# A change to a kernel

A Trainium2 kernel in raw Bass. Each change is traced through the code before it is run; then its result is given, and at the end why.

## The inputs

From the reference program:

~~~python
kernel_name = 'mk_gnn_resnorm_d1_gnn_r64_a62aba'
_drawn_inputs = setup_inputs
def setup_inputs(seed: int=0):
    np.random.seed(seed)
    _w = jnp.asarray
    def _rec_inputs():
        import jax
        import jax.numpy as jnp
        _gk = jax.random.key(seed)
        x = -0.0003713 + 1 * jax.random.normal(jax.random.fold_in(_gk, 1), (100000, 128), jnp.float32)
        src = jax.random.randint(jax.random.fold_in(_gk, 2), (50000,), 0, 100000, jnp.int32)
        dst = jnp.minimum((100000 * jax.random.uniform(jax.random.fold_in(_gk, 3), (50000,)) ** 2.0).astype(jnp.int32), 99999)
        _o = jnp.argsort(dst, stable=True)
        src = src[_o]
        dst = dst[_o]
        edge_attr_64 = 0.000155561 + 1.00019 * jax.random.normal(jax.random.fold_in(_gk, 11), (50000, 64), jnp.float32)
        return (x, src, dst, edge_attr_64)
    x, src, dst, edge_attr_64 = _rec_inputs()
    def _L0_gnn_setup():
        import jax, jax.numpy as jnp
        import numpy as np
        N, E, D, ED = (100000, 9375, 128, 64)
        RMS_EPS = 1.1920929e-07
        DEG_POWER = 0.5
        key = jax.random.key(seed)
        ks = jax.random.split(key, 12)
        s = 0.05
        return {'x': jax.random.normal(ks[0], (N, D), jnp.float32), 'edge_index': jax.random.randint(ks[1], (2, E), 0, N, jnp.int32), 'edge_attr': jax.random.normal(ks[2], (E, ED), jnp.float32), 'W1n': jax.random.normal(ks[3], (D, D), jnp.float32) * s, 'b1n': jnp.zeros((D,), jnp.float32), 'W2n': jax.random.normal(ks[4], (D, D), jnp.float32) * s, 'b2n': jnp.zeros((D,), jnp.float32), 'W1e': jax.random.normal(ks[5], (ED, D), jnp.float32) * s, 'b1e': jnp.zeros((D,), jnp.float32), 'W2e': jax.random.normal(ks[6], (D, D), jnp.float32) * s, 'b2e': jnp.zeros((D,), jnp.float32), 'gin_eps': jnp.float32(0.0), 'rms_w': jnp.ones((D,), jnp.float32)}
    _L0_gnn_all = _L0_gnn_setup()
    _L0_gnn_in = {k: v for k, v in _L0_gnn_all.items() if k in ('W1n', 'b1n', 'W2n', 'b2n', 'W1e', 'b1e', 'W2e', 'b2e', 'gin_eps', 'rms_w')}
    del _L0_gnn_all
    return {'x': x, 'src': src, 'dst': dst, 'edge_attr_64': edge_attr_64, 'L0_gnn_W1n': _L0_gnn_in['W1n'], 'L0_gnn_b1n': _L0_gnn_in['b1n'], 'L0_gnn_W2n': _L0_gnn_in['W2n'], 'L0_gnn_b2n': _L0_gnn_in['b2n'], 'L0_gnn_W1e': _L0_gnn_in['W1e'], 'L0_gnn_b1e': _L0_gnn_in['b1e'], 'L0_gnn_W2e': _L0_gnn_in['W2e'], 'L0_gnn_b2e': _L0_gnn_in['b2e'], 'L0_gnn_gin_eps': _L0_gnn_in['gin_eps'], 'L0_gnn_rms_w': _L0_gnn_in['rms_w']}
def setup_inputs(seed=0):
    import zlib
    import numpy as np
    out = dict(_drawn_inputs(seed))
    spreads = {'L0_gnn_b1n': (0.0, 0.413),
     'L0_gnn_b2n': (0.0, 0.1),
     'L0_gnn_b1e': (0.0, 2.0),
     'L0_gnn_b2e': (0.0, 2.0),
     'L0_gnn_rms_w': (1.0, 0.2)}
    factors = {'edge_attr_64': 6.833, 'L0_gnn_W1e': 6.826, 'L0_gnn_W2e': 5.415}
    for name, (base, spread) in spreads.items():
        noise = np.random.default_rng([zlib.crc32(name.encode()), seed]).standard_normal(out[name].shape)
        drawn = base * np.exp(spread * noise) if base else spread * noise
        out[name] = jnp.asarray(drawn.astype(out[name].dtype))
    for name, factor in factors.items():
        out[name] = (out[name] * factor).astype(out[name].dtype)
    return out
~~~

## The kernel

This version passes the check below. Parts that the changes do not touch are left out, as marked.

~~~python
import concourse.bass as bass
from concourse import mybir
from contextlib import ExitStack
class Count:
    def __init__(self, i, per, base, first=1, last=2):
        self.i, self.per, self.base, self.first, self.last = i, per, base, first, last
    def __add__(self, k):
        return Count(self.i, self.per, self.base + k, self.first, self.last)
    def __sub__(self, k):
        return Count(self.i, self.per, self.base - k, self.first, self.last)
    def __mul__(self, k):
        return Count(self.i, self.per * k, self.base * k, self.first, self.last)
# ... lines 13 to 21 left out
def build(nc, x, src, dst, edge_attr, W1n, b1n, W2n, b2n, W1e, b1e, W2e, b2e, gin_eps, rms_w, out):
    f32 = mybir.dt.float32
    bf16 = mybir.dt.bfloat16
    f16 = mybir.dt.float16
    i32 = mybir.dt.int32
    ALU = mybir.AluOpType
    ACT = mybir.ActivationFunctionType
    P = 128
    N, D = x.shape
    E, ED = edge_attr.shape
    RMS_EPS = 1.1920929e-07
    EPS_FLOOR = 1e-12
    LN_EPS = 1e-05
    TB = 4
    W = TB * P
    G = 7
    T = -(-E // (P * G * 2 * TB)) * G * 2 * TB
    TG = T // G
    SEG = P * TG
    BATCHES = T // TB
    GB = TG // TB
# ... lines 43 to 54 left out
    assert TG % CHUNK == 0 and T % CHUNK == 0
    DR = 4
    JOIN_STEP = 5
    JOIN_AT = 8
# ... lines 59 to 66 stand in the diff
    HIGHS = -(-N // KEYS)
# ... lines 68 to 74 stand in the diff
    BN = 16
    SPB = BN // TB
    BROWS = BN * P
    BLOCKS = -(-N // BROWS)
    LASTC = (N - (BLOCKS - 1) * BROWS) // P
    assert 0 < LASTC < BN and NREM
# ... lines 81 to 92 left out
    with ExitStack() as ctx:
        def sb(name, shape, dt=f32):
            return ctx.enter_context(nc.sbuf_tensor(name, shape, dt))
        def sem(name):
            return ctx.enter_context(nc.semaphore(name))
        def sems(name, n):
            return [sem(f"{name}{i}") for i in range(n)]
        ident = sb("ident", [P, P])
        iota_i = sb("iota_i", [P, HIGH], i32)
        iota_h = sb("iota_h", [P, HIGH], f16)
        key_i = sb("key_i", [P, KCH], i32)
        key_no = sb("key_no", [P, KCH])
        iota_x = sb("iota_x", [P, COLS], f16)
# ... lines 106 to 108 left out
        w1n = sb("w1n", [D, D])
# ... lines 110 to 113 left out
        eps1 = sb("eps1", [P, 1])
        eps_abs = sb("eps_abs", [P, 1])
        eps_sign = sb("eps_sign", [P, 1])
        eps_inv = sb("eps_inv", [P, 1])
        rms_eps = sb("rms_eps", [P, 1])
        ln_eps = sb("ln_eps", [P, 1])
        bias_r = sb("bias_r", [3, 2, D])
        bias_p = sb("bias_p", [3, 3, 2, D], bf16)
        bias = sb("bias", [P, 2, TB, D], bf16)
        sca_i = sb("sca_i", [P, T], i32)
        fin_i = sb("fin_i", [P, G], i32)
        same = sb("same", [P, G, P])
        joined = sb("joined", [P, G, D])
        thr_i = sb("thr_i", [1, BLOCKS], i32)
        counting = ctx.enter_context(ExitStack())
        def sb(name, shape, dt=f32):
            return counting.enter_context(nc.sbuf_tensor(name, shape, dt))
        hi_i = sb("hi_i", [P, T], i32)
# ... lines 132 to 139 stand in the diff
            return listing.enter_context(nc.sbuf_tensor(name, shape, dt))
        temps = [sb(name, [P, T]) for name in ("gidx", "far", "sca_f", "eqn", "new", "fst", "start", "left", "keep")]
        gidx, far, sca_f, eqn, new, fst, start, left, keep = temps
        listing.close()
        def sb(name, shape, dt=f32):
            return ctx.enter_context(nc.sbuf_tensor(name, shape, dt))
        staged = sb("staged", [P, STAGES, CHUNK, D])
        persistent, early = ctx, ctx.enter_context(ExitStack())
        def sb(name, shape, dt=f32):
            return early.enter_context(nc.sbuf_tensor(name, shape, dt))
        xs = sb("xs", [P, XS, TB, D])
        zeros = sb("zeros", [P, BN, D])
# ... lines 152 to 157 stand in the diff
        high_b = sb("high_b", [BATCHES, W], f16)
        low_m = sb("low_m", [P, P])
        up_m = sb("up_m", [P, P])
        segs = sb("segs", [P, 6, G])
        fin_no_i = sb("fin_no_i", [P, 1], i32)
        fin_no = sb("fin_no", [P, 1])
        flags = sb("flags", [P, 2, G])
        fin_f = sb("fin_f", [P, G])
        block_i = sb("block_i", [1, BLOCKS], i32)
        block_f = sb("block_f", [1, BLOCKS])
        thr_f = sb("thr_f", [1, BLOCKS])
        tops_i = sb("tops_i", [1, G - 1], i32)
        tops_f = sb("tops_f", [1, G - 1])
        src_x = sb("src_x", [P, T], i32)
        src_top = sb("src_top", [P, T])
        cont = sb("cont", [P, T])
        length = sb("length", [P, T])
        deg = sb("deg", [P, DR, TB])
        root = sb("root", [P, 2, TB])
        ds = sb("ds", [P, 2, TB])
# ... lines 178 to 191 stand in the diff
        cand_i = sb("cand_i", [P, CANDS], i32)
        cand_part_i = sb("cand_part_i", [P, 2, CANDS], i32)
        cand_key = sb("cand_key", [P, CANDS])
        cand_new = sb("cand_new", [P, CANDS])
        cand_own = sb("cand_own", [P, CANDS])
        cand_len = sb("cand_len", [P, CANDS])
        cand_len_i = sb("cand_len_i", [P, CANDS], i32)
        cand_low_i = sb("cand_low_i", [P, CANDS], i32)
        summing.close()
        def sb(name, shape, dt=f32):
            return early.enter_context(nc.sbuf_tensor(name, shape, dt))
# ... lines 203 to 209 left out
        def sb(name, shape, dt=f32):
            return persistent.enter_context(nc.sbuf_tensor(name, shape, dt))
# ... lines 212 to 233 left out
        ps = [ctx.enter_context(nc.psum_tensor(f"bank{i}", [P, 512], f32)) for i in range(8)]
# ... lines 235 to 238 left out
        dst_in = sem("dst_in")
        tops_in = sem("tops_in")
        thr_ready = sem("thr_ready")
        ea_padded = sem("ea_padded")
        wts_in = sem("wts_in")
        bias_in = sem("bias_in")
        consts = sem("consts")
# ... lines 246 to 248 left out
        dchain = sem("dchain")
        bias_ready = sem("bias_ready")
        iota_set = sem("iota_set")
        dst_set = sem("dst_set")
        dst_cols = sem("dst_cols")
        src_parts = sem("src_parts")
        src_cols = sem("src_cols")
        high_turned = sem("high_turned")
        high_ready = sem("high_ready")
        high_out = sem("high_out")
        high_hot = sem("high_hot")
        steps_ready = sem("steps_ready")
        counted = sem("counted")
        cnt_ready = sem("cnt_ready")
        cnt_turned = sem("cnt_turned")
        digits_ready = sem("digits_ready")
        cand_in = sem("cand_in")
        cand_found = sem("cand_found")
        cand_summed = sem("cand_summed")
        ends_ready = sem("ends_ready")
        ends_turned = sem("ends_turned")
        eps_ready = sem("eps_ready")
        lists_ready = sem("lists_ready")
# ... lines 272 to 329 left out
        def at(n):
            return n.value() if isinstance(n, Count) else n
        def need(eng, s, value):
            if isinstance(value, Count):
                assert value.per * value.first + value.base > 0
            if not (isinstance(value, int) and value <= 0):
                eng.wait_ge(s, at(value))
        def apart(eng, passed):
            eng.sem_inc(passed, 1)
        def run(eng, total, unroll, step, tail=0, peel=0):
            rounds = total // unroll - peel
            for n in range(unroll):
                step(n, n % unroll)
            with eng.Fori(1, rounds) as i:
                for u in range(unroll):
                    step(Count(i, unroll, u, 1, rounds), u)
            for n in range(rounds * unroll, total + tail):
                step(n, n % unroll)
        def run_nodes(eng, step, tail, begin=0):
# ... lines 349 to 386 left out
        ZERO_DMAS = ZERO_TILES + 2
        WEIGHTS = 8
        COUNTS = ((0, 1), (6, 7))
# ... lines 390 to 396 stand in the diff
            return 1 if q * 2 >= GB else 3 if pair_rows(q) else 2
        def ea_loaded(b):
            q = b // 2
            return 16 * sum(ea_dmas(k) for k in range(q % ER, q + 1, ER))
        ag_zero = agg_d[0:NPP * P, :].rearrange("(p i) d -> p i d", p=P)
        def block_rows(t, B):
            lo, w = (N - BROWS * (B + 1), BN) if B < BLOCKS - 1 else (NREM, LASTC)
# ... lines 404 to 410 left out
        def _(sp):
            def src_rows(lo, hi, s, n, landed):
                sp.dma_start(src_x[lo:hi, s * TG:s * TG + n],
                             bass.AP(src.tensor, (G - 1 - s) * SEG + lo * TG, [[TG, hi - lo], [1, n]])).then_inc(landed, 16)
# ... lines 415 to 640 left out
        def _(act):
            def dst_rows(lo, hi, s, first, n):
                act.dma_start(dst_x[lo:hi, s, first:first + n],
                              bass.AP(dst.tensor, (G - 1 - s) * SEG + lo * TG + first - 1, [[TG, hi - lo], [1, n]])
                              ).then_inc(dst_in, 16)
# ... lines 646 to 652 left out
            act.wait_ge(consts, 4)
            act.activation(iota_h[:, :], iota_i[:, :], ACT.Copy).then_inc(iota_set, 1)
            act.wait_ge(src_parts, 1)
            act.activation(src_key[:, :], src_key_i[:, :], ACT.Copy).then_inc(src_cols, 1)
# ... lines 657 to 673 stand in the diff
                act.activation(eaT[:, u % 2, :], ps[2][0:ED, :], ACT.Copy).then_inc(eaT_ready, 1)
            def edge_step(b):
                m, r = b - 3, (b - 3) % 2
                if 0 <= m < BATCHES:
                    act.wait_ge(root_ready, m + 1)
                    need(act, weighed, m - 1)
                    act.activation(ds[:, r, :], root[:, r, :], ACT.Copy, scale=eps_inv[:, 0:1]).then_inc(ds_ready, 1)
                if b < BATCHES:
                    act.wait_ge(h_done, b + 1)
                    need(act, m_done, b - 1)
                    act.activation(he[:, b % 2, :], ps[3][:, :], ACT.Relu, bias=b1e_c[:, 0:1]).then_inc(h_ready, 1)
# ... lines 685 to 713 left out
            def node_step(n, u):
# ... lines 715 to 745 left out
                for m, w in scaled_steps(n, u, 20, 16):
                    v, B, o, h = w % ZR, m // SPB, (w // SPB) % OR, (w % SPB) * TB
                    share = 3 if solo(m) else 1 if not isinstance(B, int) or B < SPLIT else 2 if B < BLOCKS - 2 else 1 if B < BLOCKS - 1 else 2 if m < STEPS - 1 else 0
                    act.wait_ge(offset_ready, at(B + 1))
                    if h == 0:
                        need(act, out_sent[o], B // OR * 16)
                    for j in range(TB - share, TB):
                        last = act.activation(on[:, o, h + j, :], z[:, v, j, :], ACT.Identity,
                                              bias=offset[:, v // SPB, h + j:h + j + 1],
# ... lines 755 to 761 left out
        def _(dve):
            done = [0]
            def link(ins):
                done[0] += 1
                ins.then_inc(dchain, 1)
                dve.wait_ge(dchain, done[0])
            dve.memset(dst_x[:, :, :], NO_NODE).then_inc(dst_padded, 1)
            dve.memset(zeros[:, :, :], 0.0).then_inc(zero_set, 1)
            dve.memset(ea[ROWS:P, :, :, :], 0.0).then_inc(ea_padded, 1)
            dve.memset(rms_eps[:, :], RMS_EPS)
            link(dve.memset(ln_eps[:, :], LN_EPS * RMS_EPS))
# ... lines 773 to 781 stand in the diff
            dve.tensor_scalar(src_key_i[:, :], src_x[:, :], KEYS - 1, None, ALU.bitwise_and)
# ... lines 783 to 815 stand in the diff
                dve.wait_ge(highq_in[0], 16)
                for c in range(KCH):
# ... lines 818 to 929 stand in the diff
                    need(dve, root_ready, b - DR + 1)
                if j == TB // 2:
                    dve.wait_ge(second_counted, b + 1)
                return dve.scalar_tensor_tensor(picked[:, j, :], iota_x[:, :], src_top[:, b * TB + j:b * TB + j + 1],
                                                count_bank(b, j), ALU.is_equal, ALU.mult,
                                                accum_out=deg[:, b % DR, j:j + 1])
            def floor_degrees(b):
                dve.wait_ge(deg_picked, b + 1)
                dve.scalar_tensor_tensor(deg[:, b % DR, :], deg[:, b % DR, :], 1.0, length[:, b * TB:(b + 1) * TB],
                                         ALU.max, ALU.mult).then_inc(deg_floored, 1)
            def invert_degrees(b):
                dve.wait_ge(deg_floored, b + 1)
                dve.reciprocal(deg[:, b % DR, :], deg[:, b % DR, :]).then_inc(deg_ready, 1)
            def sum_tile(b, j):
# ... lines 944 to 951 left out
                dve.scalar_tensor_tensor(sums[:, q, k, :], sums[:, (q - (k == 0)) % SUMP, (k - 1) % (2 * TB), :],
                                         cont[:, t:t + 1], weights[:, b % 2, j, :],
                                         ALU.mult, ALU.add).then_inc(summed, 1)
# ... lines 955 to 1020 left out
            def node_step(n, u):
# ... lines 1022 to 1085 left out
                if live(m, STEPS) and solo(m):
                    B, o, h = m // SPB, (v // SPB) % OR, (v % SPB) * TB
                    if h == 0:
                        dve.wait_ge(rstd_ready, at(B + 1))
                        need(dve, out_sent[o], B // OR * 16)
                    dve.tensor_scalar(on[:, o, h, :], z[:, v, 0, :], neg_mean[:, v // SPB, h:h + 1],
                                      rstd[:, v // SPB, h:h + 1], ALU.add, ALU.mult).then_inc(fin_ready, 1)
# ... lines 1093 to 1106 left out
        def _(pe):
            pe.wait_ge(ident_s, 1)
            pe.wait_ge(src_cols, 1)
            for j in range(TB):
# ... lines 1111 to 1131 stand in the diff
                need(pe, deg_picked if half else first_picked, b - 1)
                for tile in range(half * TB // 2, (half + 1) * TB // 2):
                    for c in range(KCH):
                        last = pe.matmul(count_bank(b, tile), picks[:, s, c, tile * P:(tile + 1) * P], digits[:, c, :],
                                         start=c == 0, stop=c == KCH - 1)
                last.then_inc(second_counted if half else first_counted, 1)
# ... lines 1138 to 1143 left out
            def edge_step(b, u):
                s, r = u % 2, (u - 1) % 2
                if live(b, BATCHES):
                    pe.wait_ge(eaT_ready, at(b + 1))
                    need(pe, h_ready, b)
                    need(pe, joined_ready, (b - 1 - JOIN_STEP) // GB)
                    pe.matmul(ps[3][:, :], w1e[:, :], eaT[:, s, :], start=True, stop=True).then_inc(h_done, 1)
# ... lines 1151 to 1154 left out
                if live(b - 1, BATCHES):
# ... lines 1156 to 1158 left out
                    pe.wait_ge(h_ready, at(b))
# ... lines 1160 to 1165 left out
                if live(b, BATCHES):
                    pick_counts(b, s, 1)
            def join_tails(s, b):
                q, k = ((s + 1) * TG - 1) // (2 * TB) % SUMP, ((s + 1) * TG - 1) % (2 * TB)
                pe.wait_ge(summed, (s + 1) * TG)
# ... lines 1171 to 1184 stand in the diff
            pe.wait_ge(digits_ready, 1)
            turn_inputs(0, 0)
            for b in range(BATCHES + JOIN_STEP + 1):
                edge_step(b, b)
            pe.wait_ge(msg_ready, BATCHES)
            pe.wait_ge(deg_picked, BATCHES)
            pe.wait_ge(joined_ready, G)
            def node_step(n, u):
                m, s = n - 4, (u - 4) % 2
                if live(m, STEPS):
# ... lines 1195 to 1197 left out
                    pe.wait_ge(hn_ready, at(m + 1))
# ... lines 1199 to 1203 left out
                if live(m, STEPS):
                    B, xsl, asl, h = place(m, u - 1)
                    pe.wait_ge(xn_in[xsl], at(block_loads(B, XR)))
# ... lines 1207 to 1242 left out
~~~

## The check

Each version is built for the chip and then run in the instruction-level simulator with its race detector on. The run must end, and the outputs must be finite and agree with the reference within bounds. A version can fail by a data race, a semaphore race, a deadlock, NaN or inf, wrong values, a read of memory that it has not written, or a refusal by the build. The simulator fills memory that was never written with NaN and refuses most reads of bytes that still belong to an earlier tile. The race detector takes semaphore waits and drains, with what follows from them, as order. Queue order serves between TensorE's matmuls and transposes, except in the row-tile case below; on another engine it does not order a compute instruction's write after an earlier compute instruction's read, whatever the distance. It also counts as data races, when nothing orders them, two engines on one PSUM bank and 32-partition quadrant, reads included; two matmuls from different row tiles of one tiling mode into one bank and quadrant; and two Pool instructions in which different Q7 cores both read or both write the same 16 partitions, the cores being counted from each operand's start partition. A wait on an engine's compute instruction covers its earlier compute instructions. Most reads of SBUF or PSUM bytes last written under another tensor's name are refused, padding included.

## Change 1, to the kernel above

~~~diff
--- before.py
+++ after.py
@@ -59,8 +59,11 @@
     ROWS = FULL_P // 32 * 32
     SKIP = 1000000.0
     BIG = 65536.0
-    HIGH = -(-N // P)
+    LOW = 2 * P
+    HIGH = -(-N // LOW)
     HIGH += HIGH % 2
+    CS = 4
+    LISTS_AT, TURN_AT, JOINS_AT, OPS = 3, 36, 42, 2
     CHUNK_BITS = 2
     KCH = 1 << CHUNK_BITS
     KEYS = KCH * P
@@ -68,7 +71,7 @@
     DIGIT = 2048
     CANDS = -(-E // DIGIT)
     COLS = HIGHS + CANDS
-    assert COLS <= W // 2 and HIGH <= HIGHS * KCH and DIGIT * CANDS < 65504
+    assert COLS <= W // 2 and 2 * HIGH <= HIGHS * KCH and HIGH <= W and DIGIT * CANDS < 65504
     assert E < 65504 and (N + P) * 2 < 2 ** 24
     NPP = N // P
     NREM = N - NPP * P
@@ -132,8 +135,6 @@
         lo_i = sb("lo_i", [P, T], i32)
         src_key_i = sb("src_key_i", [P, T], i32)
         src_top_i = sb("src_top_i", [P, T], i32)
-        oh_hi = sb("oh_hi", [P, 2, TB, HIGH], f16)
-        steps = sb("steps", [P, 2, TB, P], f16)
         counting.close()
         listing = ctx.enter_context(ExitStack())
         def sb(name, shape, dt=f32):
@@ -152,6 +153,7 @@
         dst_x = sb("dst_x", [P, G, TG + 2], i32)
         dst_hi = sb("dst_hi", [P, T])
         dst_step = sb("dst_step", [P, T])
+        dst_low = sb("dst_low", [P, BATCHES])
         src_key = sb("src_key", [P, T])
         gidx_i = sb("gidx_i", [P, G, TG], i32)
         dst_f = sb("dst_f", [P, G, TG + 2])
@@ -178,14 +180,23 @@
         digits = sb("digits", [P, KCH, COLS], f16)
         ea = sb("ea", [P, ER, 2 * TB, ED])
         highq = sb("highq", [P, ER, 2 * W], f16)
+        stepping = early.enter_context(ExitStack())
+        def sb(name, shape, dt=f32):
+            return stepping.enter_context(nc.sbuf_tensor(name, shape, dt))
+        steps = sb("steps", [P, CS, TB, LOW], f16)
+        stepping.close()
+        def sb(name, shape, dt=f32):
+            return early.enter_context(nc.sbuf_tensor(name, shape, dt))
         picks = sb("picks", [P, 2, KCH, W], f16)
         summing = early.enter_context(ExitStack())
         def sb(name, shape, dt=f32):
             return summing.enter_context(nc.sbuf_tensor(name, shape, dt))
-        cnt = sb("cnt", [P, HIGH])
-        cnt_i = sb("cnt_i", [P, HIGHS * KCH], i32)
-        digit_i = sb("digit_i", [P, HIGHS * KCH], i32)
+        oh_hi = sb("oh_hi", [P, CS, TB, HIGH], f16)
+        cnt = sb("cnt", [P, 2, HIGH])
+        cnt_i = sb("cnt_i", [P, 2, HIGH], i32)
+        digit_i = sb("digit_i", [P, 2, HIGH], i32)
         change = sb("change", [P, P])
+        corner = sb("corner", [P, 2, P])
         ones_f = sb("ones_f", [P, P])
         rows_b = sb("rows_b", [P, 3, G, P])
         masked = sb("masked", [P, G, P])
@@ -390,7 +401,7 @@
         def count_bank(b, j):
             return ps[COUNTS[b % 2][j // 2]][:, j % 2 * (W // 2):j % 2 * (W // 2) + COLS]
         DST_DMAS = G + 2
-        ROW_BANKS = ((2, 3), (0, 1), (6, 7))
+        ROW_BANKS = ((2, 3), (4, 5), (6, 7))
         def pair_rows(q):
             return max(0, min(2 * TB, LAST_T - q * 2 * TB)) if q * 2 < GB else 0
         def ea_dmas(q):
@@ -657,17 +668,17 @@
             act.activation(src_top[:, :], src_top_i[:, :], ACT.Copy).then_inc(src_cols, 1)
             act.wait_ge(high_turned, 1)
             act.activation(high_b[:, :], ps[2][0:BATCHES, :], ACT.Copy).then_inc(high_ready, 1)
+            act.wait_ge(dst_in, DST_DMAS * 16)
+            act.activation(dst_f[:, :, :], dst_x[:, :, :], ACT.Copy).then_inc(dst_set, 1)
             act.wait_ge(dst_cols, 1)
             act.wait_ge(iota_set, 1)
             def count_step(b, u):
-                s = u % 2
-                need(act, counted, b - 1)
-                for j in range(TB):
-                    act.activation(steps[:, s, j, :], iota_h[:, 0:P], ACT.Sign,
+                s = u % CS
+                need(act, counted, b - CS + 1)
+                for j in range(TB - 1):
+                    act.activation(steps[:, s, j, :], iota_h[:, 0:LOW], ACT.Sign,
                                    bias=dst_step[:, bass.ds(at(b * TB + j), 1)]).then_inc(steps_ready, 1)
-            run(act, BATCHES, 2, count_step)
-            act.wait_ge(dst_in, DST_DMAS * 16)
-            act.activation(dst_f[:, :, :], dst_x[:, :, :], ACT.Copy).then_inc(dst_set, 1)
+            run(act, BATCHES, CS, count_step)
             def take_inputs(b, u):
                 act.wait_ge(eaT_done, at(b + 1))
                 need(act, h_done, b - 1)
@@ -773,9 +784,10 @@
             def by_group(tile):
                 return tile[:, :].rearrange("p (g t) -> p g t", t=TG)
             dve.wait_ge(dst_in, DST_DMAS * 16)
-            dve.tensor_scalar(by_group(hi_i), dst_x[:, :, 1:TG + 1], 7, None, ALU.arith_shift_right)
-            link(dve.tensor_scalar(by_group(lo_i), dst_x[:, :, 1:TG + 1], P - 1, None, ALU.bitwise_and))
+            dve.tensor_scalar(by_group(hi_i), dst_x[:, :, 1:TG + 1], 8, None, ALU.arith_shift_right)
+            link(dve.tensor_scalar(by_group(lo_i), dst_x[:, :, 1:TG + 1], LOW - 1, None, ALU.bitwise_and))
             dve.tensor_copy(dst_hi[:, :], hi_i[:, :])
+            dve.tensor_copy(dst_low[:, :], lo_i[:, :].rearrange("p (b j) -> p b j", j=TB)[:, :, TB - 1])
             dve.tensor_scalar(dst_step[:, :], lo_i[:, :], -1.0, 0.5, ALU.mult, ALU.add).then_inc(dst_cols, 1)
             dve.wait_ge(src_first, 48)
             dve.wait_ge(src_rest, 16 * (G - 1))
@@ -783,33 +795,212 @@
             dve.tensor_scalar(src_top_i[:, :], src_x[:, :], 7 + CHUNK_BITS, None, ALU.arith_shift_right).then_inc(src_parts, 1)
             dve.wait_ge(iota_set, 1)
             dve.wait_ge(dst_cols, 1)
-            def count_step(b, u):
-                s = u % 2
-                need(dve, counted, b - 1)
+            dve.wait_ge(src_cols, 2)
+            dve.wait_ge(consts, 11)
+            dve.wait_ge(dst_set, 1)
+            here, before, after = dst_f[:, :, 1:TG + 1], dst_f[:, :, 0:TG], dst_f[:, :, 2:TG + 2]
+            gidx_g, far_g, sca_g, eqn_g, new_g, fst_g, start_g, left_g, keep_g = [by_group(t) for t in temps]
+            def make_lists():
+                dve.tensor_copy(gidx_g, gidx_i[:, :, :])
+                yield
+                dve.memset(keep[:, :], 1.0)
+                yield
+                dve.tensor_tensor(new_g, here, before, ALU.not_equal)
+                yield
+                dve.tensor_tensor(by_group(cont), here, before, ALU.is_equal)
+                yield
+                link(dve.tensor_tensor(eqn_g, here, after, ALU.is_equal))
+                yield
+                dve.memset(keep_g[:, :, 0:1], 0.0)
+                yield
+                dve.memset(by_group(cont)[:, :, 0:1], 0.0)
+                yield
+                dve.tensor_scalar(far[:, :], gidx[:, :], -BIG, None, ALU.add)
+                yield
+                link(dve.tensor_tensor(fst[:, :], gidx[:, :], new[:, :], ALU.mult))
+                yield
+                dve.tensor_tensor_scan(start[:, :], keep[:, :], fst[:, :], 0.0, ALU.mult, ALU.max)
+                yield
+                dve.scalar_tensor_tensor(sca_g, eqn_g, SKIP, here, ALU.mult, ALU.add)
+                yield
+                link(dve.scalar_tensor_tensor(left[:, :], eqn[:, :], -1.0, far[:, :], ALU.add, ALU.mult))
+                yield
+                dve.tensor_copy(sca_i[:, :], sca_f[:, :])
+                yield
+                for k in (1, 2, 4, 8, 16, 32):
+                    link(dve.tensor_tensor(left_g[:, :, 0:TG - k], left_g[:, :, 0:TG - k], left_g[:, :, k:TG], ALU.max))
+                    yield
+                dve.tensor_copy(rows_b[:, 0, :, :], dst_f[:, :, TG:TG + 1].to_broadcast([P, G, P]))
+                yield
+                dve.tensor_copy(rows_b[:, 1, :, :], start_g[:, :, TG - 1:TG].to_broadcast([P, G, P]))
+                yield
+                dve.tensor_copy(rows_b[:, 2, :, :], left_g[:, :, 0:1].to_broadcast([P, G, P])).then_inc(ends_ready, 1)
+                yield
+                dve.tensor_copy(block_f[:, :], block_i[:, :])
+                yield
+                dve.memset(thr_f[:, :], 1.0)
+                yield
+                dve.wait_ge(tops_in, 16)
+                link(dve.tensor_copy(tops_f[:, :], tops_i[:, :]))
+                yield
+                for k in range(G - 1):
+                    link(dve.scalar_tensor_tensor(thr_f[:, :], block_f[:, :], tops_f[:, k:k + 1], thr_f[:, :],
+                                                  ALU.is_le, ALU.add))
+                    yield
+                dve.tensor_scalar(thr_i[:, :], thr_f[:, :], 16.0, None, ALU.mult).then_inc(thr_ready, 1)
+                yield
+                dve.wait_ge(consts, 11)
+                dve.tensor_copy(key_no[:, :], key_i[:, :])
+                yield
+                dve.memset(bias[:, :, :, :], 0.0)
+                yield
+                dve.tensor_copy(fin_no[:, :], fin_no_i[:, :])
+                yield
+                dve.wait_ge(bias_in, 32)
+                for k in range(3):
+                    link(dve.tensor_copy(bias_p[:, k, :, :], bias_r[:, :, :]))
+                    yield
+                    if k < 2:
+                        link(dve.tensor_tensor(bias_r[:, :, :], bias_r[:, :, :], bias_p[:, k, :, :], ALU.subtract))
+                        yield
+                link(dve.tensor_scalar(bias_p[:, 0, :, :], bias_p[:, 0, :, :], ident[0:3, 0:1], None, ALU.mult))
+                yield
+                for k in range(1, 3):
+                    link(dve.scalar_tensor_tensor(bias_p[:, 0, :, :], bias_p[:, k, :, :], ident[0:3, k:k + 1],
+                                                  bias_p[:, 0, :, :], ALU.mult, ALU.add))
+                    yield
+                dve.tensor_copy(bias[0:3, :, :, :], bias_p[:, 0, :, :].unsqueeze(2).to_broadcast([3, 2, TB, D])
+                                ).then_inc(bias_ready, 1)
+                yield
+            def turned(k):
+                for first, n in ((0, TB), (TB, G - TB)):
+                    yield (slice(first, first + n),
+                           ps[ROW_BANKS[k][first // TB]][:, 0:n * P].rearrange("p (g q) -> p g q", q=P))
+            def make_joins():
+                dve.wait_ge(ends_turned, 1)
+                tail = dst_f[:, :, TG:TG + 1]
+                for g, row in turned(0):
+                    dve.tensor_tensor(same[:, g, :], row, tail[:, g, :].to_broadcast([P, row.shape[1], P]), ALU.is_equal)
+                    yield
+                for g, row in turned(1):
+                    dve.tensor_reduce(segs[:, 0, g], row, mybir.AxisListType.X, ALU.max)
+                    yield
+                for g, row in turned(2):
+                    last = dve.tensor_reduce(segs[:, 1, g], row, mybir.AxisListType.X, ALU.max)
+                    yield
+                link(last)
+                for s in range(1, G - 1):
+                    dve.tensor_tensor(segs[:, 0, G - 1 - s:G - s], segs[:, 0, G - 1 - s:G - s], segs[:, 0, G - s:G - s + 1], ALU.max)
+                    yield
+                    link(dve.tensor_tensor(segs[:, 1, s:s + 1], segs[:, 1, s:s + 1], segs[:, 1, s - 1:s], ALU.max))
+                    yield
+                for k, mask in ((1, low_m), (2, up_m)):
+                    for g, row in turned(k):
+                        last = dve.tensor_tensor(masked[:, g, :], row, mask[:, :].unsqueeze(1).to_broadcast([P, row.shape[1], P]),
+                                                 ALU.mult)
+                        yield
+                    link(last)
+                    link(dve.tensor_reduce(segs[:, 1 + k, :], masked[:, :, :], mybir.AxisListType.X, ALU.max))
+                    yield
+                link(dve.tensor_tensor(masked[:, :, :], same[:, :, :], up_m[:, :].unsqueeze(1).to_broadcast([P, G, P]), ALU.mult))
+                yield
+                dve.tensor_reduce(segs[:, 4, :], masked[:, :, :], mybir.AxisListType.X, ALU.max)
+                yield
+                dve.tensor_tensor(segs[:, 2, 0:G - 1], segs[:, 2, 0:G - 1], segs[:, 0, 1:G], ALU.max)
+                yield
+                link(dve.tensor_tensor(segs[:, 3, 1:G], segs[:, 3, 1:G], segs[:, 1, 0:G - 1], ALU.max))
+                yield
+                dve.tensor_tensor(start_g, start_g, segs[:, 2, :].unsqueeze(2).to_broadcast([P, G, TG]), ALU.max)
+                yield
+                link(dve.tensor_tensor(left_g, left_g, segs[:, 3, :].unsqueeze(2).to_broadcast([P, G, TG]), ALU.max))
+                yield
+                link(dve.tensor_tensor(start[:, :], start[:, :], left[:, :], ALU.add))
+                yield
+                link(dve.tensor_scalar(length[:, :], start[:, :], -1.0, BIG + 1.0, ALU.mult, ALU.add))
+                yield
+                for k in range(CANDS):
+                    c = (G - 1 - k * DIGIT // SEG) * TG + k * DIGIT % TG
+                    last = dve.scalar_tensor_tensor(cand_own[:, k:k + 1], gidx[:, c:c + 1], k * DIGIT + 1.0, length[:, c:c + 1],
+                                                    ALU.is_equal, ALU.mult)
+                    yield
+                dve.memset(ones_f[:, :], 1.0).then_inc(cand_found, 1)
+                yield
+                tail = dst_f[:, :, TG]
+                dve.tensor_scalar(flags[:, 0, :], segs[:, 4, :], 0.0, None, ALU.is_equal)
+                yield
+                dve.tensor_scalar(flags[:, 1, :], tail, float(N), None, ALU.is_lt)
+                yield
+                link(dve.tensor_scalar(fin_f[:, :], tail, fin_no[:, 0:1], None, ALU.subtract))
+                yield
+                link(dve.tensor_tensor(flags[:, 0, :], flags[:, 0, :], flags[:, 1, :], ALU.mult))
+                yield
+                link(dve.tensor_tensor(fin_f[:, :], fin_f[:, :], flags[:, 0, :], ALU.mult))
+                yield
+                link(dve.tensor_scalar(fin_f[:, :], fin_f[:, :], fin_no[:, 0:1], None, ALU.add))
+                yield
+                dve.tensor_copy(fin_i[:, :], fin_f[:, :]).then_inc(lists_ready, 1)
+                yield
+                dve.wait_ge(cand_in, 16)
+                dve.tensor_scalar(cand_part_i[:, 0, :], cand_i[:, :], KEYS - 1, None, ALU.bitwise_and)
+                yield
+                dve.tensor_scalar(cand_part_i[:, 1, :], cand_i[:, :], 7 + CHUNK_BITS, None, ALU.arith_shift_right)
+                yield
+                dve.tensor_copy(iota_x[:, 0:HIGHS], iota_h[:, 0:HIGHS])
+                yield
+                dve.memset(cand_new[:, 0:1], 1.0)
+                yield
+                link(dve.tensor_tensor(cand_new[:, 1:CANDS], cand_i[:, 1:CANDS], cand_i[:, 0:CANDS - 1], ALU.not_equal))
+                yield
+                dve.tensor_copy(cand_key[:, :], cand_part_i[:, 0, :])
+                yield
+                dve.tensor_copy(iota_x[:, HIGHS:COLS], cand_part_i[:, 1, :])
+                yield
+                dve.wait_ge(wts_in, 16 * WEIGHTS)
+                link(dve.tensor_scalar(eps1[:, :], eps1[:, :], 1.0, None, ALU.add))
+                yield
+                dve.tensor_scalar(eps_sign[:, :], eps1[:, :], 0.0, 2.0, ALU.is_ge, ALU.mult)
+                yield
+                link(dve.scalar_tensor_tensor(eps_abs[:, :], eps1[:, :], -1.0, eps1[:, :], ALU.mult, ALU.max))
+                yield
+                link(dve.tensor_scalar(eps_abs[:, :], eps_abs[:, :], EPS_FLOOR, None, ALU.max))
+                yield
+                link(dve.scalar_tensor_tensor(eps1[:, :], eps_sign[:, :], -1.0, eps_abs[:, :], ALU.add, ALU.mult))
+                yield
+                dve.tensor_scalar(w1n[:, :], w1n[:, :], eps1[:, 0:1], None, ALU.mult)
+                yield
+                dve.reciprocal(eps_inv[:, :], eps1[:, :]).then_inc(eps_ready, 1)
+                yield
+            lists, joins = make_lists(), make_joins()
+            def count_step(b):
+                s = b % CS
+                need(dve, counted, b - CS + 1)
                 for j in range(TB):
-                    dve.tensor_scalar(oh_hi[:, s, j, :], iota_h[:, :], dst_hi[:, bass.ds(at(b * TB + j), 1)], None,
-                                      ALU.is_equal).then_inc(high_hot, 1)
-            run(dve, BATCHES, 2, count_step)
-            dve.wait_ge(consts, 11)
-            dve.tensor_copy(key_no[:, :], key_i[:, :])
-            dve.memset(bias[:, :, :, :], 0.0)
-            dve.tensor_copy(fin_no[:, :], fin_no_i[:, :])
-            dve.wait_ge(bias_in, 32)
-            for k in range(3):
-                link(dve.tensor_copy(bias_p[:, k, :, :], bias_r[:, :, :]))
-                if k < 2:
-                    link(dve.tensor_tensor(bias_r[:, :, :], bias_r[:, :, :], bias_p[:, k, :, :], ALU.subtract))
-            link(dve.tensor_scalar(bias_p[:, 0, :, :], bias_p[:, 0, :, :], ident[0:3, 0:1], None, ALU.mult))
-            for k in range(1, 3):
-                link(dve.scalar_tensor_tensor(bias_p[:, 0, :, :], bias_p[:, k, :, :], ident[0:3, k:k + 1],
-                                              bias_p[:, 0, :, :], ALU.mult, ALU.add))
-            dve.tensor_copy(bias[0:3, :, :, :], bias_p[:, 0, :, :].unsqueeze(2).to_broadcast([3, 2, TB, D])
-                            ).then_inc(bias_ready, 1)
+                    t = b * TB + j
+                    if j < TB - 1:
+                        dve.tensor_scalar(oh_hi[:, s, j, :], iota_h[:, :], dst_hi[:, t:t + 1], None,
+                                          ALU.is_equal).then_inc(high_hot, 1)
+                    else:
+                        dve.tensor_scalar(steps[:, s, j, :], iota_h[:, 0:LOW], dst_low[:, b:b + 1], 0.5,
+                                          ALU.is_ge, ALU.subtract)
+                        dve.tensor_scalar(oh_hi[:, s, j, :], iota_h[:, :], dst_hi[:, t:t + 1], 2.0,
+                                          ALU.is_equal, ALU.mult).then_inc(high_hot, 1)
+                    if j % (TB // OPS) == 0 and LISTS_AT <= b:
+                        next(lists if b < JOINS_AT else joins, None)
+            for b in range(BATCHES):
+                if b == TURN_AT:
+                    for _ in lists:
+                        pass
+                count_step(b)
+            for _ in joins:
+                pass
+            dve.tensor_tensor(change[:, 1:P], ident[:, 1:P], ident[:, 0:P - 1], ALU.subtract)
+            dve.tensor_copy(change[:, 0:1], ident[:, 0:1])
+            dve.memset(corner[:, :, :], 0.0)
+            link(dve.tensor_copy(corner[:, 0, 0:1], ident[:, P - 1:P]))
+            dve.tensor_scalar(corner[:, 1, 0:1], ident[:, P - 1:P], -1.0, None, ALU.mult)
             dve.wait_ge(counted, BATCHES)
-            dve.tensor_copy(cnt[:, 0:512], ps[0][:, :])
-            dve.tensor_copy(cnt[:, 512:HIGH], ps[1][:, 0:HIGH - 512])
-            dve.tensor_tensor(change[:, 1:P], ident[:, 1:P], ident[:, 0:P - 1], ALU.subtract)
-            dve.tensor_tensor(change[:, 0:1], ident[:, 0:1], ident[:, P - 1:P], ALU.add).then_inc(cnt_ready, 1)
+            dve.tensor_copy(cnt[:, 0, :], ps[0][:, 0:HIGH])
+            dve.tensor_copy(cnt[:, 1, :], ps[1][:, 0:HIGH]).then_inc(cnt_ready, 1)
             def pick_column(b, c):
                 return dve.tensor_scalar(picks[:, b % 2, c, :], highq[:, b // 2 % ER, b % 2 * W:(b % 2 + 1) * W], key_no[:, c:c + 1], None, ALU.is_equal)
             def pick_columns(b):
@@ -818,112 +1009,24 @@
                     last = pick_column(b, c)
                 last.then_inc(picks_ready, 1)
             pick_columns(0)
-            dve.wait_ge(dst_set, 1)
-            here, before, after = dst_f[:, :, 1:TG + 1], dst_f[:, :, 0:TG], dst_f[:, :, 2:TG + 2]
-            gidx_g, far_g, sca_g, eqn_g, new_g, fst_g, start_g, left_g, keep_g = [by_group(t) for t in temps]
-            dve.tensor_copy(gidx_g, gidx_i[:, :, :])
-            dve.memset(keep[:, :], 1.0)
-            dve.tensor_tensor(new_g, here, before, ALU.not_equal)
-            dve.tensor_tensor(by_group(cont), here, before, ALU.is_equal)
-            link(dve.tensor_tensor(eqn_g, here, after, ALU.is_equal))
-            dve.memset(keep_g[:, :, 0:1], 0.0)
-            dve.memset(by_group(cont)[:, :, 0:1], 0.0)
-            dve.tensor_scalar(far[:, :], gidx[:, :], -BIG, None, ALU.add)
-            link(dve.tensor_tensor(fst[:, :], gidx[:, :], new[:, :], ALU.mult))
-            dve.tensor_tensor_scan(start[:, :], keep[:, :], fst[:, :], 0.0, ALU.mult, ALU.max)
-            dve.scalar_tensor_tensor(sca_g, eqn_g, SKIP, here, ALU.mult, ALU.add)
-            link(dve.scalar_tensor_tensor(left[:, :], eqn[:, :], -1.0, far[:, :], ALU.add, ALU.mult))
-            dve.tensor_copy(sca_i[:, :], sca_f[:, :])
-            for k in (1, 2, 4, 8, 16, 32):
-                link(dve.tensor_tensor(left_g[:, :, 0:TG - k], left_g[:, :, 0:TG - k], left_g[:, :, k:TG], ALU.max))
-            dve.tensor_copy(rows_b[:, 0, :, :], dst_f[:, :, TG:TG + 1].to_broadcast([P, G, P]))
-            dve.tensor_copy(rows_b[:, 1, :, :], start_g[:, :, TG - 1:TG].to_broadcast([P, G, P]))
-            dve.tensor_copy(rows_b[:, 2, :, :], left_g[:, :, 0:1].to_broadcast([P, G, P])).then_inc(ends_ready, 1)
-            dve.tensor_copy(block_f[:, :], block_i[:, :])
-            dve.memset(thr_f[:, :], 1.0)
-            dve.wait_ge(tops_in, 16)
-            link(dve.tensor_copy(tops_f[:, :], tops_i[:, :]))
-            for k in range(G - 1):
-                link(dve.scalar_tensor_tensor(thr_f[:, :], block_f[:, :], tops_f[:, k:k + 1], thr_f[:, :],
-                                              ALU.is_le, ALU.add))
-            dve.tensor_scalar(thr_i[:, :], thr_f[:, :], 16.0, None, ALU.mult).then_inc(thr_ready, 1)
-            dve.memset(cnt_i[:, HIGH:HIGHS * KCH], 0)
-            dve.wait_ge(cnt_turned, 1)
-            dve.tensor_scalar(cnt_i[:, 0:512], ps[4][:, :], 0.5, 0.25, ALU.mult, ALU.add)
-            link(dve.tensor_scalar(cnt_i[:, 512:HIGH], ps[5][:, 0:HIGH - 512], 0.5, 0.25, ALU.mult, ALU.add))
-            link(dve.tensor_scalar(digit_i[:, :], cnt_i[:, :], DIGIT - 1, None, ALU.bitwise_and))
-            dve.tensor_copy(digits[:, :, 0:HIGHS], digit_i[:, :].rearrange("p (h c) -> p c h", c=KCH))
-            dve.wait_ge(cand_in, 16)
-            dve.tensor_scalar(cand_part_i[:, 0, :], cand_i[:, :], KEYS - 1, None, ALU.bitwise_and)
-            dve.tensor_scalar(cand_part_i[:, 1, :], cand_i[:, :], 7 + CHUNK_BITS, None, ALU.arith_shift_right)
-            dve.tensor_copy(iota_x[:, 0:HIGHS], iota_h[:, 0:HIGHS])
-            dve.memset(cand_new[:, 0:1], 1.0)
-            link(dve.tensor_tensor(cand_new[:, 1:CANDS], cand_i[:, 1:CANDS], cand_i[:, 0:CANDS - 1], ALU.not_equal))
-            dve.tensor_copy(cand_key[:, :], cand_part_i[:, 0, :])
-            dve.tensor_copy(iota_x[:, HIGHS:COLS], cand_part_i[:, 1, :])
-            dve.wait_ge(ends_turned, 1)
-            def turned(k):
-                for first, n in ((0, TB), (TB, G - TB)):
-                    yield (slice(first, first + n),
-                           ps[ROW_BANKS[k][first // TB]][:, 0:n * P].rearrange("p (g q) -> p g q", q=P))
-            tail = dst_f[:, :, TG:TG + 1]
-            for g, row in turned(0):
-                dve.tensor_tensor(same[:, g, :], row, tail[:, g, :].to_broadcast([P, row.shape[1], P]), ALU.is_equal)
-            for g, row in turned(1):
-                dve.tensor_reduce(segs[:, 0, g], row, mybir.AxisListType.X, ALU.max)
-            for g, row in turned(2):
-                last = dve.tensor_reduce(segs[:, 1, g], row, mybir.AxisListType.X, ALU.max)
-            link(last)
-            for s in range(1, G - 1):
-                dve.tensor_tensor(segs[:, 0, G - 1 - s:G - s], segs[:, 0, G - 1 - s:G - s], segs[:, 0, G - s:G - s + 1], ALU.max)
-                link(dve.tensor_tensor(segs[:, 1, s:s + 1], segs[:, 1, s:s + 1], segs[:, 1, s - 1:s], ALU.max))
-            for k, mask in ((1, low_m), (2, up_m)):
-                for g, row in turned(k):
-                    last = dve.tensor_tensor(masked[:, g, :], row, mask[:, :].unsqueeze(1).to_broadcast([P, row.shape[1], P]),
-                                             ALU.mult)
-                link(last)
-                link(dve.tensor_reduce(segs[:, 1 + k, :], masked[:, :, :], mybir.AxisListType.X, ALU.max))
-            link(dve.tensor_tensor(masked[:, :, :], same[:, :, :], up_m[:, :].unsqueeze(1).to_broadcast([P, G, P]), ALU.mult))
-            dve.tensor_reduce(segs[:, 4, :], masked[:, :, :], mybir.AxisListType.X, ALU.max)
-            dve.tensor_tensor(segs[:, 2, 0:G - 1], segs[:, 2, 0:G - 1], segs[:, 0, 1:G], ALU.max)
-            link(dve.tensor_tensor(segs[:, 3, 1:G], segs[:, 3, 1:G], segs[:, 1, 0:G - 1], ALU.max))
-            dve.tensor_tensor(start_g, start_g, segs[:, 2, :].unsqueeze(2).to_broadcast([P, G, TG]), ALU.max)
-            link(dve.tensor_tensor(left_g, left_g, segs[:, 3, :].unsqueeze(2).to_broadcast([P, G, TG]), ALU.max))
-            link(dve.tensor_tensor(start[:, :], start[:, :], left[:, :], ALU.add))
-            link(dve.tensor_scalar(length[:, :], start[:, :], -1.0, BIG + 1.0, ALU.mult, ALU.add))
-            for k in range(CANDS):
-                c = (G - 1 - k * DIGIT // SEG) * TG + k * DIGIT % TG
-                last = dve.scalar_tensor_tensor(cand_own[:, k:k + 1], gidx[:, c:c + 1], k * DIGIT + 1.0, length[:, c:c + 1],
-                                                ALU.is_equal, ALU.mult)
-            dve.memset(ones_f[:, :], 1.0).then_inc(cand_found, 1)
-            tail = dst_f[:, :, TG]
-            dve.tensor_scalar(flags[:, 0, :], segs[:, 4, :], 0.0, None, ALU.is_equal)
-            dve.tensor_scalar(flags[:, 1, :], tail, float(N), None, ALU.is_lt)
-            link(dve.tensor_scalar(fin_f[:, :], tail, fin_no[:, 0:1], None, ALU.subtract))
-            link(dve.tensor_tensor(flags[:, 0, :], flags[:, 0, :], flags[:, 1, :], ALU.mult))
-            link(dve.tensor_tensor(fin_f[:, :], fin_f[:, :], flags[:, 0, :], ALU.mult))
-            link(dve.tensor_scalar(fin_f[:, :], fin_f[:, :], fin_no[:, 0:1], None, ALU.add))
-            dve.tensor_copy(fin_i[:, :], fin_f[:, :]).then_inc(lists_ready, 1)
             dve.wait_ge(cand_summed, 1)
-            dve.tensor_scalar(cand_len_i[:, :], ps[4][:, 0:CANDS], 0.25, None, ALU.add)
-            link(dve.tensor_tensor(cand_new[:, :], cand_new[:, :], ps[4][:, 0:CANDS], ALU.mult))
+            dve.tensor_scalar(cand_len_i[:, :], ps[2][:, 0:CANDS], 0.25, None, ALU.add)
+            link(dve.tensor_tensor(cand_new[:, :], cand_new[:, :], ps[2][:, 0:CANDS], ALU.mult))
             link(dve.tensor_scalar(cand_low_i[:, :], cand_len_i[:, :], 65536 - DIGIT, None, ALU.bitwise_and))
             link(dve.tensor_copy(cand_len[:, :], cand_low_i[:, :]))
             link(dve.scalar_tensor_tensor(cand_len[:, :], cand_new[:, :], 0.0, cand_len[:, :], ALU.is_gt, ALU.mult))
+            dve.wait_ge(cnt_turned, 1)
+            dve.tensor_scalar(cnt_i[:, 0, :], ps[4][:, 0:HIGH], 0.5, 0.25, ALU.mult, ALU.add)
+            link(dve.tensor_scalar(cnt_i[:, 1, :], ps[5][:, 0:HIGH], 0.5, 0.25, ALU.mult, ALU.add))
+            link(dve.tensor_scalar(digit_i[:, :, :], cnt_i[:, :, :], DIGIT - 1, None, ALU.bitwise_and))
+            for half in range(2):
+                dve.tensor_copy(digits[:, :, 0:HIGHS].rearrange("p (a f) h -> p f a h", f=2)[:, half, :, :],
+                                digit_i[:, half, :].rearrange("p (h a) -> p a h", a=2))
             for c in range(KCH):
                 last = dve.scalar_tensor_tensor(digits[:, c, HIGHS:COLS], cand_key[:, :], key_no[:, c:c + 1], cand_len[:, :],
                                                 ALU.is_equal, ALU.mult)
             last.then_inc(digits_ready, 1)
-            dve.wait_ge(wts_in, 16 * WEIGHTS)
-            link(dve.tensor_scalar(eps1[:, :], eps1[:, :], 1.0, None, ALU.add))
-            dve.tensor_scalar(eps_sign[:, :], eps1[:, :], 0.0, 2.0, ALU.is_ge, ALU.mult)
-            link(dve.scalar_tensor_tensor(eps_abs[:, :], eps1[:, :], -1.0, eps1[:, :], ALU.mult, ALU.max))
-            link(dve.tensor_scalar(eps_abs[:, :], eps_abs[:, :], EPS_FLOOR, None, ALU.max))
-            link(dve.scalar_tensor_tensor(eps1[:, :], eps_sign[:, :], -1.0, eps_abs[:, :], ALU.add, ALU.mult))
-            dve.tensor_scalar(w1n[:, :], w1n[:, :], eps1[:, 0:1], None, ALU.mult)
-            dve.reciprocal(eps_inv[:, :], eps1[:, :]).then_inc(eps_ready, 1)
             dve.memset(sums[:, SUMP - 1, 2 * TB - 1, :], 0.0)
-            dve.wait_ge(src_cols, 2)
             def degree(b, j):
                 if j == 0:
                     dve.wait_ge(first_counted, b + 1)
@@ -1111,21 +1214,35 @@
                 last = pe.transpose(ps[2][0:BATCHES, j * P:(j + 1) * P],
                                     src_key[:, :].rearrange("p (b j) -> p j b", j=TB)[:, j, :], ident[:, :])
             last.then_inc(high_turned, 1)
-            def count_step(b, u):
-                s = u % 2
+            def count_step(b):
+                s = b % CS
                 for j in range(TB):
-                    pe.wait_ge(high_hot, at(b * TB + j + 1))
-                    pe.wait_ge(steps_ready, at(b * TB + j + 1))
-                    first = isinstance(b, int) and b == 0 and j == 0
-                    end = isinstance(b, int) and b == BATCHES - 1 and j == TB - 1
-                    pe.matmul(ps[0][:, :], steps[:, s, j, :], oh_hi[:, s, j, 0:512], start=first, stop=end)
-                    last = pe.matmul(ps[1][:, 0:HIGH - 512], steps[:, s, j, :], oh_hi[:, s, j, 512:HIGH],
-                                     start=first, stop=end)
+                    pe.wait_ge(high_hot, b * TB + j + 1)
+                    pe.wait_ge(steps_ready, b * (TB - 1) + min(j + 1, TB - 1))
+                    first, end = b == 0 and j == 0, b == BATCHES - 1 and j == TB - 1
+                    for half in range(2):
+                        last = pe.matmul(ps[half][:, 0:HIGH], steps[:, s, j, half * P:(half + 1) * P], oh_hi[:, s, j, :],
+                                         start=first, stop=end)
                 last.then_inc(counted, 1)
-            run(pe, BATCHES, 2, count_step, peel=1)
+            def turn_rows():
+                pe.wait_ge(high_ready, 1)
+                pe.wait_ge(ends_ready, 1)
+                for k in range(3):
+                    for s in range(G):
+                        last = pe.transpose(ps[ROW_BANKS[k][s // TB]][:, s % TB * P:(s % TB + 1) * P], rows_b[:, k, s, :],
+                                            ident[:, :])
+                last.then_inc(ends_turned, 1)
+            for b in range(BATCHES):
+                if b == TURN_AT:
+                    turn_rows()
+                count_step(b)
+            pe.wait_ge(cand_found, 1)
+            pe.matmul(ps[2][:, 0:CANDS], ones_f[:, :], cand_own[:, :], start=True, stop=True).then_inc(cand_summed, 1)
             pe.wait_ge(cnt_ready, 1)
-            pe.matmul(ps[4][:, :], change[:, :], cnt[:, 0:512], start=True, stop=True)
-            pe.matmul(ps[5][:, 0:HIGH - 512], change[:, :], cnt[:, 512:HIGH], start=True, stop=True).then_inc(cnt_turned, 1)
+            pe.matmul(ps[4][:, 0:HIGH], change[:, :], cnt[:, 0, :], start=True, stop=False)
+            pe.matmul(ps[4][:, 0:HIGH], corner[:, 0, :], cnt[:, 1, :], start=False, stop=True)
+            pe.matmul(ps[5][:, 0:HIGH], change[:, :], cnt[:, 1, :], start=True, stop=False)
+            pe.matmul(ps[5][:, 0:HIGH], corner[:, 1, :], cnt[:, 0, :], start=False, stop=True).then_inc(cnt_turned, 1)
             pe.wait_ge(wts_in, 16 * WEIGHTS)
             def pick_counts(b, s, half):
                 pe.wait_ge(picks_ready, b + 1)
@@ -1171,14 +1288,6 @@
                 pe.wait_ge(h_ready, min(b + 1, BATCHES))
                 pe.matmul(ps[3][:, 0:D], same[:, s, :], sums[:, q, k, :], start=True, stop=True
                           ).then_inc(tails_summed, 1)
-            pe.wait_ge(ends_ready, 1)
-            for k in range(3):
-                for s in range(G):
-                    last = pe.transpose(ps[ROW_BANKS[k][s // TB]][:, s % TB * P:(s % TB + 1) * P], rows_b[:, k, s, :],
-                                        ident[:, :])
-            last.then_inc(ends_turned, 1)
-            pe.wait_ge(cand_found, 1)
-            pe.matmul(ps[4][:, 0:CANDS], ones_f[:, :], cand_own[:, :], start=True, stop=True).then_inc(cand_summed, 1)
             pe.wait_ge(consts, 11)
             pe.wait_ge(bias_ready, 1)
             pe.wait_ge(lists_ready, 1)
~~~

### Trace

**Step 1. Hunks in order.**
- Constants: `LOW`=256, so `HIGH`=ceil(100000/256)=391, evened to 392; new `CS`=4 and schedule points 3, 36, 42, 2.
- Assert: 2·392=784 against 196·4=784.
- SBUF: `oh_hi` and `steps` leave `counting`. `dst_low` is new. `steps` [P,4,4,256] f16 shares bytes with `picks`. `oh_hi` [P,4,4,392] joins `summing`. `cnt`, `cnt_i` and `digit_i` are reshaped. `corner` is new.
- `ROW_BANKS`: the middle pair moves from (0,1) to (4,5).
- ACT: `dst_set` moves up; three Sign ops per batch; slots mod 4.
- DVE: shift 8 and mask 255; list work becomes generators run inside the count loop; one step per batch is made on DVE; the digit layout and the order after counting change.
- PE: two 128-row halves per tile, `turn_rows` inside the loop, the cand matmul earlier and into bank 2, four difference matmuls.

**Step 2. Sizes.** E=50000 gives T=392, TG=56, BATCHES=98, GB=14, HIGHS=196, CANDS=25, COLS=221. 784<=784 holds, and 392<=512 fits a bank. `iota_h[:, 0:LOW]` takes 256 of 392 columns. The assert passes.

**Step 3. Do the slots and semaphores agree?** For slot b%4, `need(..., counted, b - CS + 1)` asks at b=4 for 1, so batch 0 is finished; at b=97 it asks for 94, so batch 93 is finished. ACT's `run` with unroll 4 has 24 rounds: ints 0..3, a loop over 4..95, then 96 and 97. The loop value's smallest count is 4+0-3=1, which passes the assert in `need`. PE waits `steps_ready` for `b * (TB - 1) + min(j + 1, TB - 1)`: 1, 2, 3, 3 in batch 0 and 294 at the end, equal to 98·3. For j=3 the DVE step write stands before the `oh_hi` write that raises `high_hot`, so that wait covers it. Counts agree.

**Step 4. Can PE and DVE lock at the interleave?** PE at b=36 waits `ends_ready`. DVE at b=36 drains `lists` first, and by then needed only `counted`>=32, which PE gives before `turn_rows`. From b=42 DVE waits `ends_turned`; PE's `turn_rows` needs only `high_ready` and `ends_ready`. ACT sets `dst_set` after `dst_in`, ahead of its count loop, so DVE's earlier wait is met. The senders of `tops_in`, `cand_in` and `consts` are left out. No printed cycle is found.

**Step 5. Is `temps` written over live `counting` bytes?** `hi_i` and `lo_i` are read by DVE ops at or before the one that raises `dst_cols`, and `dve.wait_ge(dst_cols, 1)` covers them. ACT's reads of `src_key_i` and `src_top_i` are covered by `dve.wait_ge(src_cols, 2)`. The list generator keeps its links, so the reads after writes in it are ordered. This closes on those two waits.

**Step 6. `steps` under `picks`.** Both hold 8192 bytes per partition. `pick_columns(0)` comes after `dve.wait_ge(counted, BATCHES)`; PE had waited for every step write by then. Each pick plane is wholly written before `picks_ready`. Ordered.

**Step 7. PSUM.** Banks 0 and 1 accumulate all through the count loop, and `turn_rows` now uses only 2 to 7. Bank 2's earlier reader is ACT, closed by `pe.wait_ge(high_ready, 1)`. DVE reads the six row banks before the `ones_f` memset that raises `cand_found`, which PE awaits before writing 2, 4 and 5. DVE reads 0 and 1 after `counted`, and later PE writes follow `picks_ready`. No bank conflict appears.

**Step 8. Arithmetic.** For j=3 the step is ±0.5 and the one-hot is 2, so the product is ±1. Half 0, row 0: `cnt`[0] plus row 255 (the total) gives 2·c0. Half 1, row 0: row 128 minus row 127, the latter through `corner[:, 1, :]`. Halving with 0.25 added restores the counts. Node = 256h+128·half+p; the old column is 2h+half, so c=2(h%2)+half and H=h//2. The pair `(a f) h` and `(h a)` gives exactly that map. Values are right if memory is ordered.

**Step 9. The new `corner` buffer.** The lines are:
`dve.memset(corner[:, :, :], 0.0)`
`link(dve.tensor_copy(corner[:, 0, 0:1], ident[:, P - 1:P]))`
`dve.tensor_scalar(corner[:, 1, 0:1], ident[:, P - 1:P], -1.0, None, ALU.mult)`.
The memset writes 256 columns, including column 0 of both planes. Is there a wait between it and the copy into plane 0? The memset carries no increment. `link` attaches its increment and wait to the copy, so that wait falls after the copy. It orders the memset before the third line, but not before the copy. Two DVE writes to the same 4 bytes of each partition therefore stand back to back with only queue order between them. The Trainium skill's Vector engine page says that the drain between two vector ops is not a data-visibility fence and shows a same-engine dependence failing without a semaphore. The check takes waits and drains as order and, among compute instructions, grants queue order only between TensorE's matmuls and transposes, except in the row-tile case. The other overwrites of a memset in this code have a wait between, for example: `keep` is set, then linked through `eqn_g`, before `keep_g[:, :, 0:1]`; `bias` is set, then several links pass before `bias[0:3, ...]`. No wait closes this one. The finding is a write-after-write race on `corner[:, 0, 0:1]`, in straight-line code on every run.

**Step 10. Waits lost with moved blocks.** The eps links formerly stood between the last `digits` ops and `dve.memset(sums[:, SUMP - 1, 2 * TB - 1, :], 0.0)`. Now no wait lies between the reads of `digit_i`, `cand_key` and `cand_len` and that memset. `summing` closes before lines 203 to 209, which are left out; if `sums` lies over those bytes there, this is a write after an unordered read. The place of `sums` is not printed, so this remains a possibility only.

**Step 11. Remaining operands.** `dst_low` is written from `lo_i` after a link and precedes the op that raises `dst_cols`, which DVE awaits before use. `ident` is read after `consts` 11, as in the bias code. Each accumulated pair of matmuls stays in one bank with `start` on its first. `cnt` and both corners reach PE through `cnt_ready`, which covers earlier DVE ops. Nothing illegal is seen.

**Step 12. Weighing.** Logic, counts, banks and mapping hold. The `corner` overwrite is certain on every schedule and is met first, at the end of the count loop; the `sums` memset would be the same class, later. The remaining doubt is whether the detector accepts two in-order DVE writes as ordered. The forecast is a data race.

Verdict before the run: it fails with a data race (chance of passing: 30 in 100).

### Result

The version failed with a data race.

~~~text
RaceCondition: Single-core race (core 0)
WRITE(corner) without proper synchronization with prior op WRITE(corner) which is DVE instruction #626, but this WRITE is only synchronized with DVE instructions through #603.
Prior Instruction I-9671 : DVE Memset out=[dt.float32@corner_set:[[256, 128], [1, 256]]] mode=Const constant=0 
Current Instruction I-9672 : DVE TensorCopy out=[dt.float32@corner_set:[[256, 128], [1, 1]]] in=[dt.float32@ident_set+127:[[128, 128], [1, 1]]]  update:S[dchain]++1
~~~

## Trying a fix

Step 9 found this fault: the message's Memset I-9671, DVE #626, and TensorCopy I-9672 are its two `corner` writes, with DVE order reaching only #603. The memset needs its own `link`. Step 10's possible `sums` overlap would lack a wait similarly; `digits_ready` supplies one.

~~~diff
--- before.py
+++ after.py
@@ -996,5 +996,5 @@
             dve.tensor_tensor(change[:, 1:P], ident[:, 1:P], ident[:, 0:P - 1], ALU.subtract)
             dve.tensor_copy(change[:, 0:1], ident[:, 0:1])
-            dve.memset(corner[:, :, :], 0.0)
+            link(dve.memset(corner[:, :, :], 0.0))
             link(dve.tensor_copy(corner[:, 0, 0:1], ident[:, P - 1:P]))
             dve.tensor_scalar(corner[:, 1, 0:1], ident[:, P - 1:P], -1.0, None, ALU.mult)
@@ -1027,4 +1027,5 @@
                                                 ALU.is_equal, ALU.mult)
             last.then_inc(digits_ready, 1)
+            dve.wait_ge(digits_ready, 1)
             dve.memset(sums[:, SUMP - 1, 2 * TB - 1, :], 0.0)
             def degree(b, j):
~~~

The new link makes both column copies follow the completed memset, and `done` counts the extra increment. The wait on `digits_ready` follows the DVE instruction that raises it, so it cannot lock, and it covers the last reads of `digit_i`, `cand_key` and `cand_len`. The left-out engine code, written for the earlier order, may still hide another race over reused bytes. Passing is more likely than not. Chance of passing: 79 in 100.

The patched version passed the check.

The run confirms that the patch removes the reported race and exposes no further one; it was not made on a chip. Linking the memset cures the fault and keeps the whole change. The copy's own `link` is now more order than needed. The `digits_ready` wait rests on a guess at where the left-out `sums` lies, so its need is unproven.

## Why change 1 failed

The deciding rule, that queue order on DVE does not order two overlapping writes, comes from the check as the message applies it. Nothing protected these lines before the change, because `corner` is new; the older `change` was filled by two writes to separate columns.

Whether a chip would be harmed is unclear. The Trainium skill's Vector engine page measures stale same-engine reads after writes, while the pair here is a write after an overlapping write.

The trace in hindsight. The trace's forecast was right, and by the reported cause. Step 9 decided it and holds. Recounted: HIGH 392, BATCHES 98, COLS 221, 98·3=294, the wait floor 4+0-3=1, 8192 bytes for both `steps` and `picks`.

Step 10 rested on the left-out place of `sums`. The patched version puts a wait before that memset, so its pass does not tell whether the doubt was sound. Steps 3 to 8 (counts, interleave, overlays, banks, mapping) are borne out in the simulator by that pass. Step 12's doubt about in-order DVE writes is settled by the message.

To carry over. When a change adds a fill followed by a partial overwrite on the same engine, and that engine is not TensorE, check that a semaphore wait that covers the fill, or a drain, stands between the two writes; an increment-and-wait helper wrapped around the second write orders only what comes after it.
